# A change to a kernel

A Trainium2 kernel in Tile. Each change is traced through the code before it is run; then its result is given, and at the end why.

## The inputs

From the reference program:

~~~python
kernel_name = 'mk_prb_d2_jaxref_r8_d4d57d'
~~~

The reference program's inputs, by name, type and shape:

~~~text
L0_attn_X: float32 [8, 256, 128]
L0_attn_ln_g: float32 [128]
L0_attn_ln_b: float32 [128]
L0_attn_W_up1: float32 [256, 128]
L0_attn_conv_w: float32 [256, 1, 4]
L0_attn_conv_b: float32 [256]
L0_attn_W_ll: float32 [288, 256]
L0_attn_b_ll: float32 [288]
L0_attn_A_log: float32 [256, 16]
L0_attn_W_up2: float32 [256, 128]
L0_attn_W_down: float32 [128, 256]
L0_attn_b_down: float32 [128]
L0_ffn_Wr: float32 [128, 8]
L0_ffn_W1: float32 [8, 128, 512]
L0_ffn_b1: float32 [8, 512]
L0_ffn_W2: float32 [8, 512, 128]
L0_ffn_b2: float32 [8, 128]
L1_attn_Wq: float32 [8, 16, 16]
L1_attn_Wk: float32 [8, 16, 16]
L1_attn_Wv: float32 [8, 16, 16]
L1_attn_W1: float32 [128, 128]
L1_attn_W2: float32 [128, 128]
L1_attn_gn_w: float32 [128]
L1_attn_gn_b: float32 [128]
L1_ffn_Wr: float32 [128, 16]
L1_ffn_br: float32 [16]
L1_ffn_W1: float32 [16, 128, 512]
L1_ffn_b1: float32 [16, 512]
L1_ffn_W2: float32 [16, 512, 128]
L1_ffn_b2: float32 [16, 128]
~~~

## The kernel

This version passes the check below. Parts that the changes do not touch are left out, as marked.

~~~python
from contextlib import ExitStack
import concourse.bass as bass
import concourse.tile as tile
from concourse import mybir
from concourse.masks import make_identity
from concourse._compat import with_exitstack
F32 = mybir.dt.float32
I32 = mybir.dt.int32
BF16 = mybir.dt.bfloat16
AF = mybir.ActivationFunctionType
ALU = mybir.AluOpType
AX = mybir.AxisListType
PSUM = bass.MemoryType.PSUM
P = 128
NB = 8
L = 256
NT = NB * L
NC = NT // P
DM = 128
D = 256
ND = D // P
N = 16
K = 4
E0 = 8
CAP = 512
NS = CAP // P
LO = 32
HI = CAP // LO
DI = 512
NH = DI // P
E1 = 16
HEADS = 8
HD = DM // HEADS
EPS = 1e-5
BLK = 512
NBLK = NT // BLK
NG = 4
# ... lines 38 to 43 stand in the diff
WB = DI + NH * DM + NH
@with_exitstack
def block_kernel(ctx: ExitStack, tc: tile.TileContext, a: dict, out: bass.AP):
    nc = tc.nc
    def bc(ap, axis, n):
        shape = list(ap.shape)
        shape.insert(axis, n)
        return ap.unsqueeze(axis).to_broadcast(shape)
    const = ctx.enter_context(tc.tile_pool(name="const", bufs=1))
    dram = ctx.enter_context(tc.tile_pool(name="dram", bufs=1, space=bass.MemoryType.DRAM))
    xn_d = dram.tile([NT, DM + E0], F32, name="xn_d")
    acc_d = dram.tile([NT, DM], F32, name="acc_d")
    xs_d = dram.tile([T1 * P, ROW1], F32, name="xs_d")
    C_d = dram.tile([NB, N * L], F32, name="C_d")
    y_d = dram.tile([2 * NT + T1 * P, DM], F32, name="y_d")
    ident = const.tile([P, P], F32, name="ident")
    make_identity(nc, ident)
    ones = const.tile([P, P], F32, name="ones")
    nc.gpsimd.memset(ones, 1.0)
    triu = const.tile([P, P], F32, name="triu")
    nc.gpsimd.affine_select(
        out=triu, in_=ones, compare_op=ALU.is_gt, fill=0.0, base=0,
        pattern=[[1, P]], channel_multiplier=-1,
    )
    eye = const.tile([P, BK], F32, name="eye")
    nc.vector.tensor_reduce(
        eye, ident.rearrange("p (r j) -> p j r", j=BK), AX.X, ALU.add
# ... lines 71 to 75 left out
    eps_t = const.tile([P, 1], F32, name="eps_t")
    nc.gpsimd.memset(eps_t, EPS)
    iota_i = const.tile([P, P], I32, name="iota_i")
    nc.gpsimd.iota(iota_i, pattern=[[1, P]], base=0, channel_multiplier=0)
# ... lines 80 to 82 left out
    nc.gpsimd.iota(tok_i[:, 0, :], pattern=[[0, NC]], base=0, channel_multiplier=NC)
    nc.gpsimd.iota(tok_i[:, 1, :], pattern=[[1, NC]], base=0, channel_multiplier=0)
    tok_f = const.tile([P, 2, NC], F32, name="tok_f")
    nc.vector.tensor_copy(tok_f, tok_i)
    runs = const.tile([P, E0, NC], F32, name="runs")
# ... lines 88 to 95 left out
    nc.gpsimd.iota(free_i, pattern=[[P, T1]], base=2 * NT, channel_multiplier=1)
# ... lines 97 to 99 left out
    nc.gpsimd.iota(rev_i, pattern=[[-1, E1]], base=E1, channel_multiplier=0)
    rev_f = const.tile([P, E1], F32, name="rev_f")
    nc.vector.tensor_copy(rev_f, rev_i)
    def load(name, shape, src=None, pool=const):
        t = pool.tile(shape, F32, name=name + "_sb")
        tf = t.rearrange("p a b -> p (a b)") if src is not None and len(src.shape) < len(shape) else t
        nc.sync.dma_start(tf, a[name] if src is None else src)
        return t
    mid = ctx.enter_context(tc.tile_pool(name="mid", bufs=1))
    ypr = mid.tile([P, NC, DM], F32, name="ypr")
    def order(i, j):
        tc.add_manual_dep(
            i.ins, j.ins.name,
            mybir.DependencyInfo(mybir.DependencyClass.NoSync, mybir.DependencyReason.DATA),
            reason="order",
        )
    def after_all(i, *groups):
        for g in groups:
            for j in g:
                tc.add_manual_dep(
                    i.ins, j.ins.name,
                    mybir.DependencyInfo(mybir.DependencyClass.Sync, mybir.DependencyReason.DATA),
                    reason="rows by index",
                )
    with ExitStack() as l0:
        ET = mybir.EngineType
        l0.enter_context(tc.manual_schedule(engines={ET.PE, ET.Activation, ET.DVE, ET.Pool}))
        main = l0.enter_context(tc.tile_pool(name="main", bufs=1))
        ps_u = l0.enter_context(tc.tile_pool(name="ps_u", bufs=2, space=PSUM))
        ps_y = l0.enter_context(tc.tile_pool(name="ps_y", bufs=1, space=PSUM))
        ps_m = l0.enter_context(tc.tile_pool(name="ps_m", bufs=2, space=PSUM))
        py = ps_y.tile([P, 2, 2 * L], F32, name="py")
        pyv = py[:, :, 0:L].rearrange("p i (d l) -> p i d l", d=ND)
# ... lines 133 to 144 stand in the diff
        wcv = main.tile([P, K, D], F32, name="wcv")
        An = main.tile([P, ND, N], F32, name="An")
        rA = main.tile([P, ND, N], F32, name="rA")
        def load0(*args):
            return load(*args, pool=main)
        x = main.tile([P, NC, DM], F32, name="x", tag="c8")
# ... lines 151 to 177 stand in the diff
        for j in range(2):
            nc.sync.dma_start(
                wdown[j * BK : (j + 1) * BK],
                a["wdown"].rearrange("(c i p) e -> p c i e", p=BK, i=2),
            )
        b2x = load0("b2x", [P, NB, DM])
# ... lines 184 to 265 stand in the diff
                            pu, wcv[:, k, dc * P : (dc + 1) * P], XnT[:, 2 * q + h, k : k + L],
# ... lines 267 to 306 stand in the diff
                nc.scalar.activation(z[:, dc, :], pd, AF.Abs, bias=bll_d[:, dc : dc + 1])
# ... lines 308 to 340 stand in the diff
                        nc.tensor.transpose(
                            px[:, c, kc * P : (kc + 1) * P],
                            xq[:, kc, (2 * i + c) * P : (2 * i + c + 1) * P], ident,
                        )
                b = 2 * q + i
# ... lines 346 to 358 stand in the diff
        XgT = {}
        idx = main.tile([P, E0, NS], I32, name="idx")
        gs = main.tile([P, E0, NS], F32, name="gs")
        GT = main.tile([P, P], F32, name="GT")
        tab1 = py[:, 1, L:]
        jl = tab1[:, 0:P].rearrange("p (e c) -> p e c", c=NC)
        jh = tab1[:, P:].rearrange("p (e c) -> p e c", c=NC)
        tok = tab[:, 64 : 64 + 2 * NC].rearrange("p (k c) -> p k c", k=2)
        def small(name, dt=F32, **kw):
            return main.tile([P, E0, NC], dt, name=name, **kw)
        def search():
            for i in range(30 // SB):
                nc.vector.tensor_tensor(
                    cand, bc(thr, 1, NK), bc(bits[:, i, :], 2, E0), ALU.bitwise_or
                )
                ge = main.tile([P, NK, E0, NC], BF16, name=f"ge{i}", tag="ge")
                nc.vector.tensor_tensor(
                    ge, bc(sc, 1, NK), bc(cand.bitcast(F32), 3, NC), ALU.is_ge
                )
                cp = main.tile([P, NK, E0], BF16, name=f"cp{i}", tag="cp", bufs=2)
                with nc.allow_low_precision(reason="whole numbers up to 16"):
                    nc.vector.tensor_reduce(cp, ge, AX.X, ALU.add)
                yield
                pc = bank(f"pc{i}", [P, NK, E0])
                nc.tensor.matmul(
# ... lines 384 to 386 left out
                keep = main.tile([P, NK, E0], I32, name=f"keep{i}", tag="keep", bufs=2)
                nc.vector.tensor_scalar(keep, pc, CAP - 0.5, None, ALU.is_ge)
                m = main.tile([P, E0], I32, name=f"m{i}", tag="m", bufs=2)
                with nc.allow_low_precision(reason="whole numbers up to 7"):
                    nc.vector.tensor_reduce(m, keep.rearrange("p k e -> p e k"), AX.X, ALU.add)
                nc.vector.scalar_tensor_tensor(
                    thr, m, 30 - SB * (i + 1), thr, ALU.logical_shift_left, ALU.bitwise_or
                )
            def before(v, inc, tag):
                pp = bank(f"pp_{tag}", [P, E0, NC])
# ... lines 397 to 400 left out
            def runs_before(v, tag):
                inc = small(f"inc_{tag}", tag="inc")
                nc.vector.tensor_tensor_scan(
                    inc.rearrange("p e c -> p (e c)"), runs.rearrange("p e c -> p (e c)"),
                    v.rearrange("p e c -> p (e c)"), 0.0, ALU.mult, ALU.add,
# ... lines 406 to 408 left out
            thr_b = bc(thr.bitcast(F32), 2, NC)
            gt = small("gt")
            nc.vector.tensor_tensor(gt, sc, thr_b, ALU.is_gt)
            eq = small("eq", tag="eq")
            nc.vector.tensor_tensor(eq, sc, thr_b, ALU.is_equal)
            cgt = main.tile([P, E0], F32, name="cgt")
            nc.vector.tensor_reduce(cgt, gt, AX.X, ALU.add)
            inc = runs_before(eq, "eq")
            yield
            pc = bank("pcg", [P, E0])
            nc.tensor.matmul(pc, ones, cgt, start=True, stop=True)
            pe = before(eq, inc, "eq")
            room = main.tile([P, E0], F32, name="room")
            nc.vector.tensor_scalar(room, pc, -1.0, float(CAP), ALU.mult, ALU.add)
            fit = small("fit", tag="fit")
            nc.vector.tensor_tensor(fit, pe, bc(room, 2, NC), ALU.is_lt)
# ... lines 425 to 427 left out
            G = main.tile([P, 2, NB, E0], F32, name="G")
            nc.vector.tensor_mul(
                G.rearrange("p j b e -> p e b j"), gt.rearrange("p e (b j) -> p e b j", j=2),
                sc.rearrange("p e (b j) -> p e b j", j=2),
            )
            slot = small("slot")
            nc.vector.tensor_scalar(slot, gt, -4096.0, 4096.0, ALU.mult, ALU.add)
            yield
            pp = before(gt, inc, "sel")
            nc.vector.tensor_add(slot, slot, pp)
            pg = bank("pG", [P, P])
            nc.tensor.transpose(pg, G.rearrange("p j b e -> p (j b e)"), ident)
            nc.scalar.copy(GT, pg)
            yield
# ... lines 442 to 449 left out
        def select(e):
            ol = main.tile([P, NC, LO], BF16, name=f"ol{e}", tag="ol")
            nc.vector.tensor_tensor(
                ol, bc(iota_f[:, 0:LO], 1, NC), bc(jl[:, e, :], 2, LO), ALU.is_equal
            )
            oh = main.tile([P, NC, HI], F32, name=f"oh{e}", tag="oh")
            nc.vector.tensor_tensor(
                oh, bc(iota_f[:, 0:HI], 1, NC), bc(jh[:, e, :], 2, HI), ALU.is_equal
            )
            rr = main.tile([P, NC, 2, HI], BF16, name=f"rr{e}", tag="rr")
            for k in range(2):
                nc.vector.tensor_mul(rr[:, :, k, :], oh, bc(tok[:, k, :], 2, HI))
            yield
            pi = bank(f"pi{e}", [LO, 2, HI])
# ... lines 464 to 468 left out
            tk = main.tile([P, 2, NS], I32, name=f"tk{e}", tag="tk", bufs=2)
            for g in range(P // LO):
                nc.scalar.copy(tk[g * LO : (g + 1) * LO], pi[:, :, g * NS : (g + 1) * NS])
            yield
            nc.gpsimd.tensor_add(idx[:, e, :], tk[:, 0, :], tk[:, 1, :])
            yield
            xg = main.tile([P, NS, DM + E0], F32, name=f"xg{e}", tag="xg", bufs=2)
            for s in range(NS):
# ... lines 477 to 480 left out
                if s % 2:
                    yield
            yield
            pt = bank(f"pxg{e}", [P, CAP])
            for s in range(NS):
                nc.tensor.transpose(pt[:, s * P : (s + 1) * P], xg[:, s, 0:DM], ident)
            if e % 4 == 0:
                XgT[e // 4] = main.tile(
                    [P, 4, CAP], F32, name=f"XgT{e // 4}", tag=("a8", "b8")[e // 4]
                )
            nc.scalar.copy(XgT[e // 4][:, e % 4, :], pt)
            nc.scalar.copy(gs[:, e, :], xg[:, :, DM + e])
            yield
        added = []
        def scatter(e, s, oc):
            i = nc.gpsimd.indirect_dma_start(
                out=acc_d,
                out_offset=bass.IndirectOffsetOnAxis(ap=idx[:, e, s : s + 1], axis=0),
                in_=oc, in_offset=None, compute_op=ALU.add,
            )
            if s:
                tc.declare_no_dep(
                    i.ins, group=f"added{e}", reason="an expert's rows are all different"
                )
            after_all(i, acc0, added[4 * (e - 1) : 4 * e] if e else [])
            tc.add_to_no_dep_group(f"added{e}", i.ins)
            added.append(i)
        def experts():
            w12 = {}
            def weights(e):
                w1 = main.tile([P, DI], F32, name=f"w1_{e}", tag="w1", bufs=2)
                nc.sync.dma_start(w1, a["w1_0"][e])
                w2 = main.tile([P, NH, DM], F32, name=f"w2_{e}", tag="w2", bufs=2)
# ... lines 514 to 517 left out
            for e in range(E0):
                if e + 1 < E0:
                    weights(e + 1)
                w1, w2 = w12[e]
                ht = main.tile([P, NH, CAP], F32, name=f"ht{e}", tag=("c8", "d8")[e % 2])
                for half in range(2):
                    ph = {}
                    for hc in (2 * half, 2 * half + 1):
                        ph[hc] = bank(f"ph{e}_{hc}", [P, CAP])
                        nc.tensor.matmul(
                            ph[hc], w1[:, hc * P : (hc + 1) * P], XgT[e // 4][:, e % 4, :],
                            start=True, stop=True,
                        )
                    for hc in ph:
                        nc.scalar.activation(
                            ht[:, hc, :], ph[hc], AF.Gelu, bias=b1_0[:, e, hc : hc + 1]
                        )
                    if half == 0:
                        if late is not None:
                            scatter(*late)
                            late = None
                        yield "hidden"
                exp_and_ln()
                yield
                for s in range(NS):
                    po = bank(f"po{e}_{s}", [P, DM])
# ... lines 544 to 548 left out
                    oc = main.tile([P, DM], F32, name=f"oc{e}_{s}", tag="oc", bufs=4)
                    nc.scalar.activation(oc, po, AF.Copy, scale=gs[:, e, s : s + 1])
                    if late is not None:
                        scatter(*late)
                    late = e, s, oc
                    yield
            scatter(*late)
            yield
        units = [(b, g, dc) for b in range(NB) for g in range(N // NG) for dc in range(ND)]
        PER = len(units) // NB
        Bd, Cb, pys, U, ab, hh = {}, {}, {}, {}, {}, {}
        def spread_c(b, g):
            t = main.tile([P, NG, L], F32, name=f"Cb{b}_{g}", tag="Cb", bufs=3)
            nc.sync.dma_start(
                t.rearrange("p n l -> p (n l)"),
                C_d[b, g * NG * L : (g + 1) * NG * L].partition_broadcast(P),
            )
            Cb[b, g] = t
        def spread_b(b, g):
            t = main.tile([P, 4, 2, BK], F32, name=f"Bd{b}_{g}", tag="Bd", bufs=3)
            j = 4 * (b % 2)
            for i in range(2):
                w = slice(2 * i, 2 * i + 2)
                nc.gpsimd.tensor_tensor(
                    t[:, w], eye.unsqueeze(1).unsqueeze(1).to_broadcast([P, 2, 2, BK]),
                    bc(BT[b // 2][:, j + 2 * i : j + 2 * i + 2, NG * g + 2 : NG * g + 4], 3, BK),
                    ALU.mult,
                )
            Bd[b, g] = t
        def x_times_b(k):
            b, g, dc = units[k]
            U[k] = ps_u.tile([P, NG, L], F32, name=f"u{k}", tag="u")
            for c in range(2):
                for half in range(2):
                    for r in range(2):
                        rows = slice(r * BK, (r + 1) * BK)
                        t0 = c * P + half * BK
                        nc.tensor.matmul(
                            U[k][:, 2 * r : 2 * r + 2, t0 : t0 + BK],
                            xT[b][r ^ half][rows, c, dc * P : (dc + 1) * P],
                            Bd[b, g][rows, 2 * c + half], start=True, stop=True,
                        )
        def decays(k):
            b, g, dc = units[k]
            ab[k] = main.tile([P, NG, L], F32, name=f"ab{k}", tag="ab", bufs=3)
            for n in range(NG):
                nc.scalar.activation(
                    ab[k][:, n, :], delta[b // 2][:, dc, (b % 2) * L : (b % 2 + 1) * L], AF.Exp,
                    scale=An[:, dc, g * NG + n : g * NG + n + 1],
                )
        def steps(k):
            hh[k] = main.tile([P, NG, L], F32, name=f"h{k}", tag="h", bufs=4)
            nc.vector.scalar_tensor_tensor(U[k], ab[k], -1.0, U[k], ALU.add, ALU.mult)
            nc.vector.memset(ab[k][:, :, 0:1], 0.0)
            hf, af, uf = (t.rearrange("p n l -> p (n l)") for t in (hh[k], ab[k], U[k]))
            return nc.vector.tensor_tensor_scan(hf, af, uf, 0.0, ALU.mult, ALU.add)
        def times_c(k, w):
            b, g, dc = units[k]
            nc.gpsimd.tensor_mul(hh[k][:, w], hh[k][:, w], Cb[b, g][:, w])
        def sums(k):
            b, g, dc = units[k]
            for n in range(NG):
                for i, j in ((0, 0), (1, 1), (0, 1), (1, 0)):
                    rows, cols = slice(i * BK, (i + 1) * BK), slice(j * BK, (j + 1) * BK)
                    nc.tensor.matmul(
                        pyv[cols, i, dc, :], dg[rows, dc, g * NG + n, :],
                        hh[k][rows, n, j * P : (j + 1) * P],
                        start=(g == 0 and dc == 0 and n == 0),
                        stop=(k % PER == PER - 1 and n == NG - 1),
                    )
        def gated(b):
            t = gate[b // 2][:, :, :, b % 2, :]
            nc.vector.tensor_mul(t, pyv, t)
        def down(b):
            po = [bank(f"pyo{b}_{j}", [P, DM]) for j in range(2)]
            for d in range(ND):
                for i in range(2):
                    for j in range(2):
                        rows = slice(j * BK, (j + 1) * BK)
                        nc.tensor.matmul(
                            po[j], gate[b // 2][rows, i, d, b % 2, :], wdown[rows, d, i, :],
                            start=(d == 0 and i == 0), stop=False,
                        )
            for j in range(2):
                rows = slice(j * BK, (j + 1) * BK)
# ... lines 634 to 668 stand in the diff
                nc.gpsimd.tensor_add(t, t, xn[:, 4 * h : 4 * h + 4, :])
                yield
                nc.gpsimd.tensor_add(t, t, bc(bdown, 1, 4))
# ... lines 672 to 693 stand in the diff
                sums(k - 2)
            if part == "hidden":
                next(work)
            if 1 <= k <= len(units):
                times_c(k - 1, slice(0, NG))
            if k + 2 < len(units):
                decays(k + 2)
                if dc == 0:
                    spread_c(*units[k + 2][0:2])
            if k + 4 < len(units) and dc == 0:
                spread_b(*units[k + 4][0:2])
            if k < len(units):
                if k >= PER + 4 and (k - 4) % PER == 0:
                    down((k - 4) // PER - 1)
            elif k == len(units) + 1:
                gated(NB - 1)
# ... lines 710 to 719 stand in the diff
                running.append(t)
                chosen += 1
            if k == 20:
                i = nc.sync.dma_start(xs_v[:, :, 0 : DM + 1], bc(zrow, 1, T1))
                after_all(i, [scanned])
                unused.append(i)
            if k == 40:
                with nc.allow_non_contiguous_dma(reason="one word of each row"):
                    unused.append(
                        nc.sync.dma_start(xs_v[:, :, DM + 1 :], free_i.bitcast(F32).unsqueeze(2))
                    )
        for _ in work:
            pass
        for t in running:
            for _ in t:
                pass
    l1 = ctx.enter_context(ExitStack())
    l1.enter_context(tc.manual_schedule(engines={ET.PE, ET.Activation, ET.DVE}))
    main = l1.enter_context(tc.tile_pool(name="main1", bufs=1))
    work = l1.enter_context(tc.tile_pool(name="work1", bufs=2))
    ps_a = l1.enter_context(tc.tile_pool(name="ps_a", bufs=6, space=PSUM))
    ps_r = l1.enter_context(tc.tile_pool(name="ps_r", bufs=2, space=PSUM))
    def bank1(name, shape):
        return ps_a.tile(shape, F32, name=name, tag="a")
    x1 = main.tile([P, NC, DM], F32, name="x1")
    accv = acc_d.rearrange("(p c) d -> p c d", p=P)
    quarter = [slice(4 * q, 4 * q + 4) for q in range(4)]
# ... lines 747 to 764 left out
    for k in range(2):
        nc.gpsimd.iota(
            xk[:, :, k, DM + 1].bitcast(I32), pattern=[[1, NC]], base=k * NT,
            channel_multiplier=NC,
        )
    xn = xk[:, :, 0, 0:DM]
    st = main.tile([P, NC, 6], F32, name="st1")
    mv = main.tile([P, NC, 2], F32, name="mv1")
    sd = main.tile([P, NC], F32, name="sd1")
    rs = main.tile([P, NC], F32, name="rs1")
    xnT = main.tile([P, NT], F32, name="xn1T")
# ... lines 776 to 778 left out
    nc.scalar.copy(wv, pw)
    nc.scalar.activation(sd[:, 0:1], eps_t, AF.Sqrt)
    pl = bank1("pl1", [P, NC, E1])
    def deviation(q):
# ... lines 783 to 786 left out
        for c in range(4 * q, 4 * q + 4):
            nc.vector.bn_aggr(mv[:, c, :], st[:, c, :])
        nc.scalar.activation(sd[:, qs], mv[:, qs, 1], AF.Sqrt, bias=eps_t)
    def normal(q):
        qs = quarter[q]
        nc.vector.reciprocal(rs[:, qs], sd[:, qs])
        pt = bank1(f"pt1_{q}", [P, BLK])
        for c in range(4 * q, 4 * q + 4):
            nc.vector.tensor_scalar(
                xn[:, c, :], x1[:, c, :], mv[:, c, 0:1], rs[:, c : c + 1],
                ALU.subtract, ALU.mult,
            )
        for j in range(4):
            nc.tensor.transpose(pt[:, j * P : (j + 1) * P], xn[:, 4 * q + j, :], ident)
        nc.scalar.copy(xnT[:, q * BLK : (q + 1) * BLK], pt)
    def logits(q):
        for c in range(4 * q, 4 * q + 4):
            nc.tensor.matmul(
                pl[:, c, :], xnT[:, c * P : (c + 1) * P], wr1, start=True, stop=True
# ... lines 806 to 814 left out
    exp_and_ln()
    decay = main.tile([P, HEADS, 3 * P], F32, name="decay_sb")
    last = nc.vector.tensor_copy(rs[:, 0:1], rs[:, 0:1])
    after_all(nc.sync.dma_start(decay, a["decay"]), [last])
    qk = {}
    def project_qk(q, g):
        for nm, w in (("q", wq[g]), ("k", wk[g])):
            t = main.tile([P, BLK], F32, name=f"{nm}T{g}_{q}", tag=f"{nm}T{g}", bufs=2)
            pq = bank1(f"p{nm}{g}_{q}", [P, BLK])
            nc.tensor.matmul(pq, w, xnT[:, q * BLK : (q + 1) * BLK], start=True, stop=True)
            nc.scalar.copy(t, pq)
            qk[q, nm, g] = t
    def project_v(q):
        pv = bank1(f"pv{q}", [P, 4, DM])
        for j in range(4):
            c = 4 * q + j
            nc.tensor.matmul(pv[:, j, :], xnT[:, c * P : (c + 1) * P], wv, start=True, stop=True)
        for g in range(2):
            nc.scalar.copy(
# ... lines 834 to 837 left out
    nc.vector.tensor_add(pr, pl, bc(br1, 1, NC))
    mx = main.tile([P, NC], F32, name="mx1")
    nc.vector.tensor_reduce(mx, pr, AX.X, ALU.max)
    nc.vector.tensor_sub(pr, pr, bc(mx, 2, E1))
    nc.scalar.activation(pr, pr, AF.Exp)
    for g in range(2):
        project_qk(0, g)
    sm = main.tile([P, NC], F32, name="sm1")
    nc.vector.tensor_reduce(sm, pr, AX.X, ALU.add)
    nc.vector.reciprocal(sm, sm)
    nc.vector.tensor_mul(pr, pr, bc(sm, 2, E1))
    sg = main.tile([P, NT], F32, name="sg")
    for q in range(NBLK):
        pg = bank1(f"pgl{q}", [P, BLK])
        nc.tensor.matmul(pg, w1a, xnT[:, q * BLK : (q + 1) * BLK], start=True, stop=True)
        nc.scalar.activation(sg[:, q * BLK : (q + 1) * BLK], pg, AF.Silu)
    nc.scalar.copy(xk[:, :, 1, 0:DM], xn)
    left = main.tile([P, NC, E1], F32, name="left")
    hits = []
    for k in range(2):
        src = left if k else pr
        g = xk[:, :, k, DM]
        nc.vector.tensor_reduce(g, src, AX.X, ALU.max)
        hit = main.tile([P, NC, E1], F32, name=f"hit{k}")
        nc.vector.tensor_tensor(hit, src, bc(g, 2, E1), ALU.is_equal)
        nc.vector.tensor_mul(hit, hit, bc(rev_f, 1, NC))
        nc.vector.tensor_reduce(mx, hit, AX.X, ALU.max)
        nc.vector.tensor_tensor(hit, bc(rev_f, 1, NC), bc(mx, 2, E1), ALU.is_equal)
# ... lines 866 to 871 left out
        for part in range(2):
# ... lines 873 to 892 left out
    def values(b, g, sts, pret):
        b0 = (b % 2) * L
        z = vz[(b // 2) % 2]
        for part in range(2):
            for i in range(4):
                cols = slice(part * 2 * P, (part + 2) * P if part == 0 else 3 * P)
# ... lines 899 to 903 left out
    def norm(q, pret):
        cols = slice(q * BLK, (q + 1) * BLK)
# ... lines 906 to 912 left out
        nc.scalar.activation(sq, pvar, AF.Sqrt, bias=eps_t)
# ... lines 914 to 954 left out
    first = scores(0, 0)
# ... lines 956 to 962 left out
    base = main.tile([P, E1], F32, name="base")
# ... lines 964 to 975 left out
    first = decayed(0, 0, first)
# ... lines 977 to 997 left out
    def gate_rows(q):
        pt = bank1(f"pgt{q}", [E1, BLK])
# ... lines 1000 to 1005 left out
    def rows(g):
# ... lines 1007 to 1010 left out
    def weights(t, after=None):
# ... lines 1012 to 1018 left out
    def tile_in(t):
        pt = bank1(f"pxt{t}", [P, P])
# ... lines 1021 to 1023 left out
    def tile_hidden(t):
# ... lines 1025 to 1031 left out
        for hc in range(NH):
            nc.scalar.activation(
                hids[t][:, hc, :], ph[:, hc, :], AF.Relu,
                bias=w[:, DI + NH * DM + hc : DI + NH * DM + hc + 1],
# ... lines 1036 to 1038 left out
        py = bank1(f"py1_{t}", [P, DM])
# ... lines 1040 to 1065 left out
    def group(i):
# ... lines 1067 to 1080 left out
        waiting.append((b, g, new, prets[q]))
    waiting = []
# ... lines 1083 to 1120 left out
    for q in range(4):
# ... lines 1122 to 1125 left out
        xq = x1[:, quarter[q], :]
# ... lines 1127 to 1166 left out
    w1, b1, w2 = np.asarray(w1), np.asarray(b1), np.asarray(w2)
    w2 = w2.reshape(E1, NH, P, DM).transpose(0, 2, 1, 3).reshape(E1, P, NH * DM)
# ... lines 1169 to 1171 left out
def _layout(i):
# ... lines 1173 to 1175 left out
    wll, bll = np.asarray(i["L0_attn_W_ll"]), np.asarray(i["L0_attn_b_ll"])
# ... lines 1177 to 1216 left out
def kernel(**inputs):
# ... lines 1218 to 1221 left out
    for name, v in _layout(inputs).items():
        arrays[f"in_{name}_dram"] = v
        args[name] = nc.dram_tensor(
# ... lines 1225 to 1231 left out
~~~

## The check

Each version is built for the chip and then run in the instruction-level simulator with its race detector on. The run must end, and the outputs must be finite and agree with the reference within bounds. A version can fail by a data race, a semaphore race, a deadlock, NaN or inf, wrong values, a read of memory that it has not written, or a refusal by the build. The simulator fills memory that was never written with NaN and refuses most reads of bytes that still belong to an earlier tile. Tile gives a tile its slot at its first write; tiles of one tag take their slots in the order in which the code first writes them, while other ready work may be reordered; a deadlock over slots is found when the kernel is built.

## Change 1, to the kernel above

~~~diff
--- before.py
+++ after.py
@@ -38,6 +38,7 @@
 EXP_LN = 6
 PADL = L + K - 1
 SB = 3
+WARM = 24
 BK = 64
 T1 = 2 * NT // P + E1 - 1
 ROW1 = DM + 2
@@ -133,12 +134,14 @@
         tab = py[:, 0, L:]
         def bank(name, shape):
             return ps_m.tile(shape, F32, name=name, tag="m")
-        def exp_and_ln():
+        def set_of(n):
             nc.scalar.add_instruction(
                 mybir.InstLoadActFuncSet(
-                    name=nc.get_next_instruction_name(), act_func_set_id=EXP_LN, ins=[], outs=[]
-                )
-            )
+                    name=nc.get_next_instruction_name(), act_func_set_id=n, ins=[], outs=[]
+                )
+            )
+        def exp_and_ln():
+            set_of(EXP_LN)
         dg = main.tile([P, ND, N, BK], F32, name="dg")
         sc = main.tile([P, E0, NC], F32, name="sc")
         XnT = main.tile([P, NB, PADL], F32, name="XnT")
@@ -151,27 +154,27 @@
         xv = a["x"].rearrange("(c p) d -> p c d", p=P)
         for q in range(4):
             nc.sync.dma_start(x[:, 4 * q : 4 * q + 4, :], xv[:, 4 * q : 4 * q + 4, :])
-        alog = load0("alog", [P, ND, N], a["alog"].rearrange("(c p) n -> p c n", p=P))
+        ln_g = load0("ln_g", [P, 1])
+        ln_b = load0("ln_b", [P, 1])
         wup1 = load0("wup1", [P, D])
         conv_w = main.tile([P, K, D], F32, name="conv_w", tag="Cb", bufs=3)
         nc.sync.dma_start(
             conv_w.rearrange("p k d -> p (k d)"),
             a["conv_w"].rearrange("k d -> (k d)").partition_broadcast(P),
         )
-        ln_g = load0("ln_g", [P, 1])
-        ln_b = load0("ln_b", [P, 1])
+        conv_b = load0("conv_b", [P, ND])
+        alog = load0("alog", [P, ND, N], a["alog"].rearrange("(c p) n -> p c n", p=P))
+        wll = load0("wll", [P, ND, D + 2 * N], a["wll"].rearrange("(c p) e -> p c e", p=P))
+        bll_d = load0("bll_d", [P, ND])
+        bll_bc = load0("bll_bc", [2 * N, 1])
+        wup2 = load0("wup2", [P, D])
         wr0 = load0("wr0", [P, E0])
-        conv_b = load0("conv_b", [P, ND])
         NK = (1 << SB) - 1
         bits = main.tile([P, 30 // SB, NK], I32, name="bits")
         nc.sync.dma_start(
             bits.rearrange("p a b -> p (a b)"),
             a["bits"].rearrange("a b -> (a b)").partition_broadcast(P),
         )
-        wup2 = load0("wup2", [P, D])
-        wll = load0("wll", [P, ND, D + 2 * N], a["wll"].rearrange("(c p) e -> p c e", p=P))
-        bll_d = load0("bll_d", [P, ND])
-        bll_bc = load0("bll_bc", [2 * N, 1])
         bdown = load0("bdown", [P, DM], a["bdown"].partition_broadcast(P))
         b1_0 = load0("b1_0", [P, E0, NH])
         wdown = main.tile([P, ND, 2, DM], F32, name="wdown_sb")
@@ -184,82 +187,86 @@
         st = main.tile([P, NC, 6], F32, name="st")
         mv = main.tile([P, NC, 2], F32, name="mv")
         sd = main.tile([P, NC], F32, name="sd")
-        exp_and_ln()
-        nc.scalar.activation(An, alog, AF.Exp)
+        rs = main.tile([P, NC], F32, name="rs")
+        vi = main.tile([P, NC], F32, name="vi")
+        nm = main.tile([P, NC], F32, name="nm")
+        rv = main.tile([P, NC], F32, name="rv")
+        xn = main.tile([P, NC, DM], F32, name="xn", tag="d8")
+        xh = main.tile([P, NC, DM], F32, name="xh", tag="a8")
+        xnT = main.tile([P, NT], F32, name="xnT", tag="b8")
         nc.scalar.activation(sd[:, 0:1], eps_t, AF.Sqrt)
         nc.gpsimd.memset(XnT[:, :, 0 : K - 1], 0.0)
-        for c in range(NC):
-            if c == 8:
-                nc.vector.tensor_scalar(An, An, -1.0, None, ALU.mult)
-                nc.vector.reciprocal(rA, An)
+        nc.gpsimd.tensor_tensor(wcv, bc(wup1, 1, K), conv_w, ALU.mult)
+        def variance(c):
             nc.vector.bn_stats(st[:, c, :], x[:, c, :])
             nc.vector.bn_aggr(mv[:, c, :], st[:, c, :])
-        nc.scalar.activation(sd, mv[:, :, 1], AF.Sqrt, bias=eps_t)
-        for dc in range(ND):
-            for n in range(0, N, 8):
-                nc.gpsimd.tensor_tensor(
-                    dg[:, dc, n : n + 8], bc(eye, 1, 8), bc(rA[:, dc, n : n + 8], 2, BK), ALU.mult
-                )
-        nc.gpsimd.tensor_tensor(wcv, bc(wup1, 1, K), conv_w, ALU.mult)
-        rs = main.tile([P, NC], F32, name="rs")
-        nc.vector.reciprocal(rs, sd)
-        vi = main.tile([P, NC], F32, name="vi")
-        nc.vector.tensor_mul(vi, mv[:, :, 1], rs)
-        nc.vector.tensor_mul(vi, vi, rs)
-        nc.scalar.activation(vi, vi, AF.Sqrt, bias=eps_t)
-        nm = main.tile([P, NC], F32, name="nm")
-        nc.vector.scalar_tensor_tensor(nm, mv[:, :, 0], -1.0, rs, ALU.mult, ALU.mult)
-        xn = main.tile([P, NC, DM], F32, name="xn", tag="d8")
-        xh = main.tile([P, NC, DM], F32, name="xh", tag="a8")
-        def normalize(c):
-            nc.vector.tensor_scalar(
-                xn[:, c, :], x[:, c, :], mv[:, c, 0:1], rs[:, c : c + 1], ALU.subtract, ALU.mult
-            )
-        normalize(0)
-        nc.vector.reciprocal(vi, vi)
-        rv = main.tile([P, NC], F32, name="rv")
-        nc.vector.tensor_mul(rv, rs, vi)
-        nc.vector.tensor_mul(nm, nm, vi)
-        xnT = main.tile([P, NT], F32, name="xnT", tag="b8")
-        pts = {}
-        def transposes(h, lo, src, nm_):
-            if lo == 0:
-                pts[h, nm_] = ps_u.tile([P, 8, P], F32, name=f"pt_{nm_}{h}", tag="u")
-            for j in range(lo, lo + 4):
-                nc.tensor.transpose(pts[h, nm_][:, j, :], src[:, 8 * h + j, :], ident)
-        for h in range(2):
-            for g in range(2):
-                q = 2 * h + g
-                cols = slice(q * BLK, (q + 1) * BLK)
-                for c in range(4 * q, 4 * q + 4):
-                    nc.scalar.activation(
-                        xh[:, c, :], x[:, c, :], AF.Identity,
-                        bias=nm[:, c : c + 1], scale=rv[:, c : c + 1],
-                    )
-                    if c:
-                        normalize(c)
-                transposes(h, 4 * g, xh, "xh")
-                transposes(h, 4 * g, xn, "xn")
-                nc.scalar.activation(
-                    XnT[:, 2 * q : 2 * q + 2, K - 1 :],
-                    pts[h, "xh"][:, 4 * g : 4 * g + 4, :].rearrange("p (b j) l -> p b (j l)", j=2),
-                    AF.Identity, bias=ln_b, scale=ln_g,
-                )
-                nc.vector.tensor_copy(
-                    xnT[:, cols], pts[h, "xn"][:, 4 * g : 4 * g + 4, :].rearrange("p j l -> p (j l)")
-                )
+        def deviations(cs):
+            nc.scalar.activation(sd[:, cs], mv[:, cs, 1], AF.Sqrt, bias=eps_t)
+            nc.vector.reciprocal(rs[:, cs], sd[:, cs])
+            nc.vector.tensor_mul(vi[:, cs], mv[:, cs, 1], rs[:, cs])
+            nc.vector.tensor_mul(vi[:, cs], vi[:, cs], rs[:, cs])
+            nc.scalar.activation(vi[:, cs], vi[:, cs], AF.Sqrt, bias=eps_t)
+            nc.vector.scalar_tensor_tensor(
+                nm[:, cs], mv[:, cs, 0], -1.0, rs[:, cs], ALU.mult, ALU.mult
+            )
+            nc.vector.reciprocal(vi[:, cs], vi[:, cs])
+            nc.vector.tensor_mul(rv[:, cs], rs[:, cs], vi[:, cs])
+            nc.vector.tensor_mul(nm[:, cs], nm[:, cs], vi[:, cs])
+        def inner(c):
+            nc.scalar.activation(
+                xh[:, c, :], x[:, c, :], AF.Identity, bias=nm[:, c : c + 1], scale=rv[:, c : c + 1]
+            )
+        def inner_rows(c0, n, name):
+            pt = bank(f"pt_xh{name}", [P, n, P])
+            for j in range(n):
+                nc.tensor.transpose(pt[:, j, :], xh[:, c0 + j, :], ident)
+            nc.scalar.activation(
+                XnT[:, c0 // 2 : (c0 + n) // 2, K - 1 :],
+                pt.rearrange("p (b j) l -> p b (j l)", j=2),
+                AF.Identity, bias=ln_b, scale=ln_g,
+            )
+        def outer(q):
+            for c in range(4 * q, 4 * q + 4):
+                nc.vector.tensor_scalar(
+                    xn[:, c, :], x[:, c, :], mv[:, c, 0:1], rs[:, c : c + 1], ALU.subtract, ALU.mult
+                )
+        def outer_rows(q):
+            pt = bank(f"pt_xn{q}", [P, 4, P])
+            for j in range(4):
+                nc.tensor.transpose(pt[:, j, :], xn[:, 4 * q + j, :], ident)
+            nc.scalar.copy(xnT[:, q * BLK : (q + 1) * BLK], pt.rearrange("p j l -> p (j l)"))
+        warm = bank("warm", [P, P])
+        for _ in range(WARM):
+            nc.tensor.matmul(warm, ident, ident, start=True, stop=True)
+        for c in range(4):
+            variance(c)
+        deviations(slice(0, 4))
+        for c in range(4, NC):
+            variance(c)
+        for c in range(2):
+            inner(c)
+        inner_rows(0, 2, "0a")
+        for c in range(2, 4):
+            inner(c)
+        deviations(slice(4, NC))
+        inner_rows(2, 2, "0b")
         xn_dv = xn_d.rearrange("(p c) d -> p c d", p=P)
-        nc.sync.dma_start(xn_dv[:, :, 0:DM], xn)
         xm = {}
         gate, delta, xT, BT = {}, {}, {}, {}
-        def front(q):
-            cols = slice(q * BLK, (q + 1) * BLK)
-            win = slice(2 * q, 2 * q + 2)
-            xq = main.tile([P, ND, BLK], F32, name=f"xm{q}", tag="xm")
-            gq = main.tile([P, 2, ND, 2, P], F32, name=f"gate{q}", tag="gate", bufs=2)
-            xm[q], gate[q] = xq, gq
+        def front(q, hs=(0, 1)):
+            h0, n = hs[0], len(hs)
+            W = n * L
+            ts = slice(h0 * L, h0 * L + W)
+            win = slice(2 * q + h0, 2 * q + h0 + n)
+            at_once = q == 0 and h0 == 0
+            if h0 == 0:
+                xm[q] = main.tile([P, ND, BLK], F32, name=f"xm{q}", tag="xm")
+                gate[q] = main.tile([P, 2, ND, 2, P], F32, name=f"gate{q}", tag="gate", bufs=2)
+                delta[q] = main.tile([P, ND, BLK], F32, name=f"delta{q}", tag="delta", bufs=2)
+                BT[q] = main.tile([P, 8, N + 2], F32, name=f"BT{q}", tag="BT", bufs=2)
+            xq, gq, dq, BTq = xm[q], gate[q], delta[q][:, :, ts], BT[q]
             for dc in range(ND):
-                for h in range(2):
+                for h in hs:
                     pu = bank(f"pu{dc}_{h}_{q}", [P, L])
                     for k in range(K):
                         nc.tensor.matmul(
@@ -267,40 +274,41 @@
                             start=(k == 0), stop=(k == K - 1),
                         )
                     nc.scalar.activation(
-                        xq[:, dc, h * L : (h + 1) * L], pu, AF.Silu if q == 0 else AF.Identity,
+                        xq[:, dc, h * L : (h + 1) * L], pu, AF.Silu if at_once else AF.Identity,
                         bias=conv_b[:, dc : dc + 1],
                     )
                     yield
-            for i in range(2):
-                pg = bank(f"pg{i}_{q}", [P, ND, 2, P])
-                for dc in range(ND):
-                    for j in range(2):
-                        nc.tensor.matmul(
-                            pg[j * BK : (j + 1) * BK, dc],
-                            wup2[:, dc * P + i * BK : dc * P + (i + 1) * BK],
-                            XnT[:, win, K - 1 + j * P : K - 1 + (j + 1) * P],
-                            start=True, stop=True,
-                        )
-                if q == 0:
-                    nc.scalar.activation(gq[:, i], pg, AF.Silu)
-                else:
-                    nc.scalar.copy(gq[:, i], pg)
-            yield
-            if q:
-                for f in (
-                    xq.rearrange("p d l -> p (d l)"), gq.rearrange("p i d b l -> p (i d b l)")
-                ):
+            def gates():
+                for i in range(2):
+                    pg = bank(f"pg{i}_{q}_{h0}", [P, ND, n, P])
+                    for dc in range(ND):
+                        for j in range(2):
+                            nc.tensor.matmul(
+                                pg[j * BK : (j + 1) * BK, dc],
+                                wup2[:, dc * P + i * BK : dc * P + (i + 1) * BK],
+                                XnT[:, win, K - 1 + j * P : K - 1 + (j + 1) * P],
+                                start=True, stop=True,
+                            )
+                    nc.scalar.copy(gq[:, i, :, h0 : h0 + n, :], pg)
+            def silu_gates():
+                for i in range(2):
+                    f = gq[:, i, :, h0 : h0 + n, :]
+                    if n == 2:
+                        f = f.rearrange("p d b l -> p (d b l)")
                     nc.scalar.activation(f, f, AF.Silu)
+            if not at_once:
+                gates()
+                yield
+                nc.scalar.activation(xq[:, :, ts], xq[:, :, ts], AF.Silu)
+                silu_gates()
             exp_and_ln()
-            dq = main.tile([P, ND, BLK], F32, name=f"delta{q}", tag="delta", bufs=2)
-            z = main.tile([P, ND, BLK], F32, name=f"z{q}", tag="z")
-            w = main.tile([P, ND, BLK], F32, name=f"w{q}", tag="w")
-            delta[q] = dq
+            z = main.tile([P, ND, BLK], F32, name=f"z{q}_{h0}", tag="z")[:, :, 0:W]
+            w = main.tile([P, ND, BLK], F32, name=f"w{q}_{h0}", tag="w")[:, :, 0:W]
             for dc in range(ND):
-                pd = bank(f"pd{dc}_{q}", [P, BLK])
+                pd = bank(f"pd{dc}_{q}_{h0}", [P, W])
                 for kc in range(ND):
                     nc.tensor.matmul(
-                        pd, wll[:, kc, dc * P : (dc + 1) * P], xq[:, kc, :],
+                        pd, wll[:, kc, dc * P : (dc + 1) * P], xq[:, kc, ts],
                         start=(kc == 0), stop=(kc == ND - 1),
                     )
                 nc.scalar.activation(dq[:, dc, :], pd, AF.Relu, bias=bll_d[:, dc : dc + 1])
@@ -308,33 +316,33 @@
                 yield
             nc.scalar.activation(z, z, AF.Exp, scale=-1.0)
             nc.scalar.activation(w, z, AF.Identity, bias=ones[:, 0:1])
-            pb = bank(f"pbc{q}", [2 * N, BLK])
+            pb = bank(f"pbc{q}_{h0}", [2 * N, W])
             for kc in range(ND):
                 nc.tensor.matmul(
-                    pb, wll[:, kc, D:], xq[:, kc, :], start=(kc == 0), stop=(kc == ND - 1)
-                )
-            BC = main.tile([2 * N, BLK], F32, name=f"BC{q}", tag="BC")
+                    pb, wll[:, kc, D:], xq[:, kc, ts], start=(kc == 0), stop=(kc == ND - 1)
+                )
+            BC = main.tile([2 * N, BLK], F32, name=f"BC{q}_{h0}", tag="BC")[:, 0:W]
             nc.scalar.activation(BC, pb, AF.Identity, bias=bll_bc)
             nc.sync.dma_start(
-                C_d[2 * q : 2 * q + 2].rearrange("b (n l) -> n b l", l=L),
+                C_d[2 * q + h0 : 2 * q + h0 + n].rearrange("b (n l) -> n b l", l=L),
                 BC[N:, :].rearrange("n (b l) -> n b l", l=L),
             )
             yield
             nc.vector.scalar_tensor_tensor(z, w, -1.0, z, ALU.add, ALU.subtract)
             nc.scalar.activation(w, w, AF.Ln)
-            BTq = main.tile([P, 8, N + 2], F32, name=f"BT{q}", tag="BT", bufs=2)
-            BT[q] = BTq
-            pbt = bank(f"pbt{q}", [P, 8, N + 2])
+            js = range(4 * h0, 4 * (h0 + n))
+            jn = slice(4 * h0, 4 * (h0 + n))
+            pbt = bank(f"pbt{q}_{h0}", [P, 8, N + 2])
             own = [(slice(0, BK), slice(2, N + 2)), (slice(BK, P), slice(0, N))]
             for rows, at in own:
-                for j in range(8):
+                for j in js:
                     nc.tensor.matmul(
-                        pbt[rows, j, at], BC[0:N, j * BK : (j + 1) * BK], ident[0:N, 0:N],
-                        start=True, stop=True,
+                        pbt[rows, j, at], BC[0:N, j * BK - h0 * L : (j + 1) * BK - h0 * L],
+                        ident[0:N, 0:N], start=True, stop=True,
                     )
             for rows, at in own:
-                nc.scalar.copy(BTq[rows, :, at], pbt[rows, :, at])
-            for i in range(2):
+                nc.scalar.copy(BTq[rows, jn, at], pbt[rows, jn, at])
+            for i in hs:
                 px = bank(f"pxT{q}_{i}", [P, 2, D])
                 for c in range(2):
                     for kc in range(ND):
@@ -346,13 +354,23 @@
                 xTb = main.tile([P, 2, D], F32, name=f"xT{b}", tag="xT", bufs=3)
                 xSb = main.tile([P, 2, D], F32, name=f"xS{b}", tag="xS", bufs=3)
                 nc.scalar.copy(xTb, px)
-                nc.sync.dma_start(xSb[0:BK], xTb[BK:P])
-                nc.sync.dma_start(xSb[BK:P], xTb[0:BK])
+                if at_once:
+                    nc.vector.tensor_copy(xSb[0:BK], px[BK:P])
+                    nc.vector.tensor_copy(xSb[BK:P], px[0:BK])
+                else:
+                    nc.sync.dma_start(xSb[0:BK], xTb[BK:P])
+                    nc.sync.dma_start(xSb[BK:P], xTb[0:BK])
                 xT[b] = xTb, xSb
-                if i == 0:
-                    nc.gpsimd.tensor_sub(dq, dq, z)
-                    yield
+                if i == h0:
+                    (nc.vector if at_once else nc.gpsimd).tensor_sub(dq, dq, z)
+                    if n == 2:
+                        yield
             nc.vector.tensor_add(dq, dq, w)
+            if at_once:
+                yield
+                gates()
+                silu_gates()
+                exp_and_ln()
             yield
         thr = tab[:, 0:E0].bitcast(I32)
         cand = tab[:, E0 : E0 + NK * E0].bitcast(I32).rearrange("p (k e) -> p k e", k=NK)
@@ -634,35 +652,37 @@
                 nc.tensor.matmul(po[j], GT[rows, :], b2x[rows, b, :], start=False, stop=True)
             for j in range(2):
                 nc.scalar.copy(ypr[:, 2 * b + j, :], po[j])
-        pl = bank("pl", [P, NC, E0])
-        for c in range(NC):
-            nc.tensor.matmul(
-                pl[:, c, :], xnT[:, c * P : (c + 1) * P], wr0, start=True, stop=True
-            )
-        mx = main.tile([P, NC], F32, name="mx")
-        nc.vector.tensor_reduce(mx, pl, AX.X, ALU.max)
-        ex = main.tile([P, NC, E0], F32, name="ex")
-        nc.vector.tensor_tensor(ex, pl, bc(mx, 2, E0), ALU.subtract)
-        exp_and_ln()
-        nc.scalar.activation(ex, ex, AF.Exp)
-        sm = main.tile([P, NC], F32, name="sm")
-        nc.vector.tensor_reduce(sm, ex, AX.X, ALU.add)
-        nc.vector.reciprocal(sm, sm)
-        nc.vector.tensor_mul(ex, ex, bc(sm, 2, E0))
-        nc.sync.dma_start(xn_dv[:, :, DM:], ex)
-        nc.vector.tensor_copy(sc, ex.rearrange("p c e -> p e c"))
-        nc.vector.memset(thr, 0)
-        find = search()
-        next(find)
-        for i, _ in enumerate(front(0)):
-            if i % 2 and i < 10:
-                next(find)
-        spread_c(0, 0)
-        spread_b(0, 0)
-        spread_b(0, 1)
-        decays(0)
-        x_times_b(0)
-        decays(1)
+        def others():
+            for q in range(1, 4):
+                for c in range(4 * q, 4 * q + 4):
+                    inner(c)
+                inner_rows(4 * q, 4, str(q))
+                outer(q - 1)
+                outer_rows(q - 1)
+                yield
+            outer(3)
+            outer_rows(3)
+            nc.sync.dma_start(xn_dv[:, :, 0:DM], xn)
+            yield
+            pl = bank("pl", [P, NC, E0])
+            for c in range(NC):
+                nc.tensor.matmul(
+                    pl[:, c, :], xnT[:, c * P : (c + 1) * P], wr0, start=True, stop=True
+                )
+            mx = main.tile([P, NC], F32, name="mx")
+            nc.vector.tensor_reduce(mx, pl, AX.X, ALU.max)
+            ex = main.tile([P, NC, E0], F32, name="ex")
+            nc.vector.tensor_tensor(ex, pl, bc(mx, 2, E0), ALU.subtract)
+            nc.scalar.activation(ex, ex, AF.Exp)
+            yield
+            sm = main.tile([P, NC], F32, name="sm")
+            nc.vector.tensor_reduce(sm, ex, AX.X, ALU.add)
+            nc.vector.reciprocal(sm, sm)
+            nc.vector.tensor_mul(ex, ex, bc(sm, 2, E0))
+            nc.sync.dma_start(xn_dv[:, :, DM:], ex)
+            nc.vector.tensor_copy(sc, ex.rearrange("p c e -> p e c"))
+            nc.vector.memset(thr, 0)
+            yield from search()
         def base():
             for h in range(4):
                 t = x[:, 4 * h : 4 * h + 4, :]
@@ -672,22 +692,45 @@
                 yield
             acc0.append(nc.sync.dma_start(acc_d.rearrange("(p c) d -> p c d", p=P), x))
         acc0 = []
-        running = [find, base()]
-        START = {0: [front, 1], 17: [front, 2], 33: [front, 3]}
+        for i, _ in enumerate(front(0, (0,))):
+            if i == 2:
+                nc.scalar.activation(An, alog, AF.Exp)
+                nc.vector.tensor_scalar(An, An, -1.0, None, ALU.mult)
+                nc.vector.reciprocal(rA, An)
+                for dc in range(ND):
+                    for n in range(0, N, 8):
+                        nc.gpsimd.tensor_tensor(
+                            dg[:, dc, n : n + 8], bc(eye, 1, 8), bc(rA[:, dc, n : n + 8], 2, BK),
+                            ALU.mult,
+                        )
+            if i == 5:
+                spread_c(0, 0)
+                spread_b(0, 0)
+                spread_b(0, 1)
+                decays(0)
+                x_times_b(0)
+                decays(1)
+        find = others()
+        running = [front(0, (1,)), find]
+        START = {2: front(1), 17: front(2), 33: front(3)}
         SEL0 = None
         chosen = 0
-        PACE = 5
+        first = None
+        PACE = 6
         work = experts()
         for k in range(len(units) + 4):
             if k in START:
-                f, q = START[k]
-                running.insert(0, f(q))
+                running.insert(0, START[k])
             if k < len(units):
                 if k >= PER + 2 and (k - 2) % PER == 0:
                     gated((k - 2) // PER - 1)
                 b, g, dc = units[k]
                 scanned = steps(k)
-            part = next(work, None) if 0 in XgT else None
+            part = None
+            if first is None and 0 in XgT:
+                first = k + 1
+            if first is not None and k >= first and (k - first) % PACE < 5:
+                part = next(work, None)
             if k + 1 < len(units):
                 x_times_b(k + 1)
             if 2 <= k < len(units) + 2:
@@ -710,10 +753,13 @@
             elif k == len(units) + 2:
                 down(NB - 1)
             for t in list(running):
-                if next(t, 0) == 0:
-                    running.remove(t)
-                    if t is find:
-                        SEL0 = k + 1
+                for _ in range(2 if SEL0 is None else 1):
+                    if next(t, 0) == 0:
+                        running.remove(t)
+                        if t is find:
+                            SEL0 = k + 1
+                            running.append(base())
+                        break
             if SEL0 is not None and k >= SEL0 and (k - SEL0) % PACE == 0 and chosen < E0:
                 t = select(chosen)
                 next(t)
~~~

### Trace

1. The diff, hunk by hunk.
 - Constants: `WARM = 24`.
 - `exp_and_ln` now calls `set_of`.
 - The input loads are reordered on the sync queue.
 - The prologue is rewritten: `An`/`rA`/`dg` move later, and statistics are taken for columns 0–3 and then 4–15. `xh`/`xn` transposes move from `ps_u` (tag u) to `ps_m` (tag m, 2 slots), and warm matmuls into `warm` are added.
 - `front(q, hs)` can now do half a window. It uses tags xm, z, w, BC (pool `main`, bufs=1) and gate, delta, BT (bufs=2).
 - `xSb` of batch 0 is copied by VectorE from PSUM.
 - The router and search move into the generator `others()`.
 - The driver runs `front(0, (0,))` to its end, sets `running = [front(0, (1,)), find]`, sets `START = {2: front(1), 17: ..., 33: ...}`, takes two steps per trip while `SEL0 is None`, uses `PACE = 6`, and appends `base()` late.

2. Warm bank: `warm = bank("warm", [P, P])` is 512 bytes in one m slot, written 24 times by PE and never read. Its release depends only on those matmuls, and each has `start=True`. `ident` is built beforehand. Closed.

3. Prologue statistics. `deviations(slice(0, 4))` follows `variance(0..3)`, and `inner(0..3)` reads `nm` and `rv` columns 0–3 written there. `deviations(slice(4, NC))` follows `variance(c)` for 4..15 and precedes `inner(4)` in `others()`. `inner_rows(0, 2, "0a")` fills `XnT[:, 0:1]` and `"0b"` fills `XnT[:, 1:2]`, so both halves of q=0 are there. `front(1)` needs windows 2 and 3, filled by the first trip of `others()` (`inner_rows(4, 4, "1")`, windows 2:4). `find` takes its first step in trip k=0, and `front(1)` enters at k=2. Those bytes are written first.

4. Run `front(0, (0,))`: h0=0, n=1, `at_once` true. Yields: two after `pu` (i=0, 1), two after `pd` (i=2, 3), one after the `C_d` store (i=4), one before `gates()` (i=5), one at the end (i=6). At i=2 the code writes `An`, `rA`, `dg`; `decays(0)` at i=5 reads `An` after that. By i=5, `BT[0]` rows j=0..3, `xT[0]` and `delta[0][:, :, 0:256]` are written. `spread_b(0, *)` uses j=0..3 only. Is the gate written before `gated(0)` at k=10? It is, at i=6.

5. Operands of the new copy: `nc.vector.tensor_copy(xSb[0:BK], px[BK:P])` has one PSUM input at partition 64 and an SBUF output at 0. VectorE may read PSUM, and quadrant starts are kept. Legal. `z` sliced to W=256 has shape [128, 2, 256] and matches `dq`; `pd` is [128, 256], 1 KiB, inside a bank.

6. Tags with one slot across the halves: `z0_1`, `w0_1` and `BC0_1` come after `front(0, (0,))` is fully emitted, so their predecessors have no later accessors. `xm[0]` is not renewed by the second half (`if h0 == 0`). Its last readers are therefore in `front(0, (1,))`. Question: does `front(1)`, which does take a new `xm` tile, start after those readers?

7. Steps of `front(0, (1,))`, `at_once` false, hs=(1,): call 1 is `pu0_1_0`; call 2 is `pu1_1_0`; call 3 is `gates()`; call 4 is Silu and `pd0_0_1`; call 5 is `pd1_0_1`; call 6 is Exp, `pb` and the `C_d` store; call 7 is `pbt`, the `pxT0_1` transposes and the end yield; call 8 ends it. Calls 5, 6 and 7 still read `xm[0]`: `xq[:, kc, ts]` in `pd` and `pb`, `xq[:, kc, (2 * i + c) * P : ...]` in the transposes.

8. Trips: `for _ in range(2 if SEL0 is None else 1)` with SEL0 still None (search has ten rounds and cannot be over). k=0 emits calls 1–2, k=1 emits calls 3–4. At k=2, `running.insert(0, START[k])` puts `front(1)` at the head, so its calls 1 and 2 are emitted before call 5 of the half front.

9. `front(1)` call 1: `xm[q] = main.tile(..., tag="xm")`, then four `pu` matmuls into a fresh m bank, then `nc.scalar.activation(xq[:, dc, h * L : (h + 1) * L], pu, ...)`. That activation is the first write of `xm[1]`. The pool is `main` with `bufs=1` and the tag gives no count, so it must wait until `xm[0]` is released, which needs all accessors of `xm[0]`, calls 5–7 included.

10. Can calls 5–7 run ahead? `tc.manual_schedule(engines={ET.PE, ET.Activation, ET.DVE, ET.Pool})` keeps those engines in written order. PE order is: `pu0_0_1`, `pu0_1_1`, then `pd1_0_1`. With two m slots, the two `pu` banks hold both until ScalarE reads them, and those reads are the very activations that wait (the first on `xm`, the second behind it). `pd1_0_1` cannot get a bank. Even with banks free, call 5's Relu and Abs sit behind the stuck activation on ScalarE, and call 6's `pb` and call 7's transposes want banks that ScalarE must drain.

11. Did the earlier driver have this? There `front(0)` ran to its end before the unit loop, so `front(1)` at k=0 found `xm[0]` finished.

12. Nothing shortens the count: a start at k=4 would find all eight calls done, but the key is 2.

13. Remaining places. `base()` late: ht0 takes tag c8 from `x`, and `base` gets about seven calls before the experts' first step; its last adds are on Pool and need only units whose `decays` were emitted two trips earlier, so no second cycle shows. `xn` (d8) is read by `base` before `ht1`. `rA`/`dg` precede `sums(0)`. The left-out lines of `experts` and `search` cannot alter step 9.

14. Weighing: the order in steps 8–10 is fixed by the generator counts and the in-order engines, so the cycle exists on every schedule and should be found while the kernel is built, before any value is computed. No other fault was found. The forecast is a deadlock over the single `xm` slot.

Verdict before the run: it deadlocks (chance of passing: 4 in 100).

### Result

The version deadlocked.

~~~text
DeadlockException: Deadlock detected!
Tile w1_2_1980 (needed by I-1981, InstDMACopy from kernel.py::530) is waiting for a slot of tag 'w1' of pool 'main' (bufs=2); all of that tag's slots are held by w1_0_1584, w1_1_1588.
Tile w2_2_1982 (needed by I-1983, InstDMACopy from kernel.py::532) is waiting for a slot of tag 'w2' of pool 'main' (bufs=2); all of that tag's slots are held by w2_0_1586, w2_1_1590.
Tile xm1_570 (needed by I-579, InstActivation from kernel.py::276) is waiting for a slot of tag 'xm' of pool 'main' (bufs=1); all of that tag's slots are held by xm0_271.
Tile pd1_0_1_586 (needed by I-587, InstMatmult from kernel.py::310) is waiting for a slot of tag 'm' of pool 'ps_m' (bufs=2); all of that tag's slots are held by pu0_0_1_574, pu0_1_1_580.
If the tiles on a line above must be live at the same time, raise bufs= for their tag or give some of them another tag.
  line 1274, in kernel: with tile.TileContext(nc) as tc:
~~~

## Trying a fix

Steps 8 to 11 found it: xm1_570 waits for xm0_271, and pd1_0_1_586 for the m slots of pu0_0_1_574 and pu0_1_1_580; the w1 and w2 lines follow. Key 2 in START set it off. front(1) must start after call 8, so key 4.

~~~diff
--- before.py
+++ after.py
@@ -713,5 +713,5 @@
         find = others()
         running = [front(0, (1,)), find]
-        START = {2: front(1), 17: front(2), 33: front(3)}
+        START = {4: front(1), 17: front(2), 33: front(3)}
         SEL0 = None
         chosen = 0
~~~

At two calls a trip, front(0, (1,)) makes calls 7 and 8 at k=3, so every reader of xm[0] precedes the xm[1] write. front(1) then ends about k=9, before spread_b needs BT[1] at k=12 and decays needs delta[1] at k=14. xT of batch 3 comes after x_times_b(7). The main remaining risk is a second fault hidden behind the deadlock, in the late base(), the search or the left-out lines. Chance of passing: 85 in 100.

The patched version passed the check.

The pass confirms that key 4 orders the single `xm` slot; the patched version was not run on a chip. It cures the fault for the check and keeps the change, giving up two trips of `front(1)` beside `front(0, (1,))`. "front(1) must start after call 8" is false: call 7 holds the last `xm[0]` reader and call 8 only ends the generator. Key 3 would still put `front(1)` ahead of call 7.

## Why change 1 failed

The deciding rule is that a tile's slot is freed only after all its accessors. It comes from Tile and is borne out by the message. Under `manual_schedule` a waiting write on a listed engine holds back the later work of that engine, and whatever waits for that work is held too. Here the remaining `xm[0]` readers are on TensorE, and `pd1_0_1` waits for an `m` bank that only the held ScalarE reads can free. In the original driver `front(0)` ran to its end before the unit loop, which kept `front(1)` off a live `xm` tile.

On a chip. The build stops while the instructions are being ordered, so no program exists and nothing reaches a chip.

The trace in hindsight. The forecast was right, and steps 8 to 10 decided it. One step is loose. Step 13 says `base` gets "about seven calls before the experts' first step"; by the printed yields it is eight. `select(0)` likely sets `XgT` on its seventh call, in trip `SEL0 + 6`, and `first` then becomes `SEL0 + 8`. Eight is also the number of Pool adds in `base`. That step's "need only units whose `decays` were emitted two trips earlier" names no data dependence, since the adds name `x`, `xn` and `bdown`; it can be meant only of the Pool work written ahead of them. The step also takes the adds for the end of the matter and misses `base`'s ninth call, the `acc_d` store, which reads `x` too. By the same count that store is written after the first write of `ht0`, in the same trip. It is issued from `nc.sync`, which `manual_schedule` does not list, so it need not wait behind that write. The step also leans on left-out lines of `select` and `experts`. The pass of the patched version settles its doubt about a second cycle, since those lines stay.

To carry over. When a generator is split and interleaved with its successor under a manual schedule, find for each shared tag the tile whose slot the successor takes, and count the calls until its last accessor on a manually ordered engine is emitted. The successor's first write to the tag must come after every accessor that would otherwise wait behind it, through its own engine or through another slot. An accessor on a queue outside the manual schedule may be written later if nothing it needs waits behind that write.
